# Staging of the late expert weight loads around the last attention output, with the router-column fill and the expert loop that depend on them

A Trainium2 kernel in raw Bass, reviewed for correctness before it was run.

## The reference

~~~python
import numpy as np
import jax
import jax.numpy as jnp
def _softmax(x, axis=-1):
    return jax.nn.softmax(x, axis=axis)
def _gelu(x):
    return jax.nn.gelu(x, approximate=True)
def _silu(x):
    return jax.nn.silu(x)
def _sigmoid(x):
    return jax.nn.sigmoid(x)
def _layernorm(x, axis=-1, eps=1e-05):
    m = jnp.mean(x, axis=axis, keepdims=True)
    v = jnp.var(x, axis=axis, keepdims=True)
    return (x - m) / jnp.sqrt(v + eps)
def _scatter_add(tgt, idx, src, axis=0):
    return tgt.at[idx].add(src)
def _segment_sum(src, seg, n):
    return jax.ops.segment_sum(src, seg, n)
kernel_name = 'mk_adaln_d1_jaxref_r8_c9245c'
def setup_inputs(seed: int=0):
    np.random.seed(seed)
    _w = jnp.asarray
    def _L0_attn_setup():
        import jax, jax.numpy as jnp
        import numpy as np
        HEAD_NUM = 16
        ROPE_BASE = 10000.0
        def _rotate_half(x):
            x_even = x[..., ::2]
            x_odd = x[..., 1::2]
            return jnp.stack((-x_odd, x_even), axis=-1).reshape(x.shape)
        def _rope_cos_sin(seq_len, head_dim):
            half = head_dim // 2
            inv_freq = 1.0 / ROPE_BASE ** (jnp.arange(half, dtype=jnp.float32) / half)
            t = jnp.arange(seq_len, dtype=jnp.float32)
            freqs = t[:, None] * inv_freq[None, :]
            cos = jnp.repeat(jnp.cos(freqs), 2, axis=-1)
            sin = jnp.repeat(jnp.sin(freqs), 2, axis=-1)
            return (cos, sin)
        key = jax.random.key(seed)
        ks = jax.random.split(key, 9)
        B, S, H = (2, 256, 256)
        std = 1.0 / np.sqrt(H)
        return {'x': jax.random.normal(ks[0], (B, S, H), jnp.float32), 'Wq': jax.random.normal(ks[1], (H, H), jnp.float32) * std, 'bq': jax.random.normal(ks[2], (H,), jnp.float32) * std, 'Wk': jax.random.normal(ks[3], (H, H), jnp.float32) * std, 'bk': jax.random.normal(ks[4], (H,), jnp.float32) * std, 'Wv': jax.random.normal(ks[5], (H, H), jnp.float32) * std, 'bv': jax.random.normal(ks[6], (H,), jnp.float32) * std, 'Wo': jax.random.normal(ks[7], (H, H), jnp.float32) * std, 'bo': jax.random.normal(ks[8], (H,), jnp.float32) * std}
    _L0_attn_in = _L0_attn_setup()
    def _L0_ffn_setup():
        import jax, jax.numpy as jnp
        import numpy as np
        TOP_K = 8
        CAPACITY = 128
        key = jax.random.key(seed)
        k1, k2, k3, k4 = jax.random.split(key, 4)
        B, S, H, E, I = (2, 128, 256, 64, 96)
        hidden_states = jax.random.normal(k1, (B, S, H), dtype=jnp.float32)
        router_weight = jax.random.normal(k2, (E, H), dtype=jnp.float32) * 0.02
        gate_up_proj = jax.random.normal(k3, (E, H, 2 * I), dtype=jnp.float32) * 0.02
        down_proj = jax.random.normal(k4, (E, I, H), dtype=jnp.float32) * 0.02
        return {'hidden_states': hidden_states, 'router_weight': router_weight, 'gate_up_proj': gate_up_proj, 'down_proj': down_proj}
    _L0_ffn_in = _L0_ffn_setup()
    _L0_c = _w((lambda *s: np.random.randn(*s).astype(np.float32) * 0.05)(4, 256))
    _L0_wmod = _w((lambda *s: np.random.randn(*s).astype(np.float32) * 0.05)(256, 6 * 256) * 256 ** (-0.5))
    _d = {'L0_attn_x': _L0_attn_in['x'], 'L0_attn_Wq': _L0_attn_in['Wq'], 'L0_attn_bq': _L0_attn_in['bq'], 'L0_attn_Wk': _L0_attn_in['Wk'], 'L0_attn_bk': _L0_attn_in['bk'], 'L0_attn_Wv': _L0_attn_in['Wv'], 'L0_attn_bv': _L0_attn_in['bv'], 'L0_attn_Wo': _L0_attn_in['Wo'], 'L0_attn_bo': _L0_attn_in['bo'], 'L0_ffn_router_weight': _L0_ffn_in['router_weight'], 'L0_ffn_gate_up_proj': _L0_ffn_in['gate_up_proj'], 'L0_ffn_down_proj': _L0_ffn_in['down_proj'], 'L0_c': _L0_c, 'L0_wmod': _L0_wmod}
    _x0 = _d['L0_attn_x']
    _d['L0_attn_x'] = jax.random.normal(jax.random.fold_in(jax.random.key(seed), 1), (4, 256, 256), dtype=_x0.dtype)
    del _x0
    return _d
def reference(L0_attn_x, L0_attn_Wq, L0_attn_bq, L0_attn_Wk, L0_attn_bk, L0_attn_Wv, L0_attn_bv, L0_attn_Wo, L0_attn_bo, L0_ffn_router_weight, L0_ffn_gate_up_proj, L0_ffn_down_proj, L0_c, L0_wmod):
    def _L0_attn_ref(x, Wq, bq, Wk, bk, Wv, bv, Wo, bo):
        import jax, jax.numpy as jnp
        import numpy as np
        HEAD_NUM = 16
        ROPE_BASE = 10000.0
        def _rotate_half(x):
            x_even = x[..., ::2]
            x_odd = x[..., 1::2]
            return jnp.stack((-x_odd, x_even), axis=-1).reshape(x.shape)
        def _rope_cos_sin(seq_len, head_dim):
            half = head_dim // 2
            inv_freq = 1.0 / ROPE_BASE ** (jnp.arange(half, dtype=jnp.float32) / half)
            t = jnp.arange(seq_len, dtype=jnp.float32)
            freqs = t[:, None] * inv_freq[None, :]
            cos = jnp.repeat(jnp.cos(freqs), 2, axis=-1)
            sin = jnp.repeat(jnp.sin(freqs), 2, axis=-1)
            return (cos, sin)
        B, S, H = x.shape
        nh = HEAD_NUM
        d = H // nh
        scale = jnp.float32(np.sqrt(d))
        def proj(W, b):
            y = x @ W.T + b
            return y.reshape(B, S, nh, d).transpose(0, 2, 1, 3)
        Q = proj(Wq, bq)
        K = proj(Wk, bk)
        V = proj(Wv, bv)
        cos, sin = _rope_cos_sin(S, d)
        Q = Q * cos + _rotate_half(Q) * sin
        K = K * cos + _rotate_half(K) * sin
        scores = jnp.einsum('bhqd,bhkd->bhqk', Q, K) / scale
        causal = jnp.tril(jnp.ones((S, S), dtype=bool))
        scores = jnp.where(causal, scores, jnp.float32(-jnp.inf))
        attn = jax.nn.softmax(scores, axis=-1)
        out = jnp.einsum('bhqk,bhkd->bhqd', attn, V)
        out = out.transpose(0, 2, 1, 3).reshape(B, S, H)
        return out @ Wo.T + bo
    def _L0_ffn_ref(hidden_states, router_weight, gate_up_proj, down_proj):
        import jax, jax.numpy as jnp
        import numpy as np
        TOP_K = 8
        CAPACITY = 128
        B, S, H = hidden_states.shape
        E = router_weight.shape[0]
        K, C = (TOP_K, CAPACITY)
        x = hidden_states.reshape(-1, H)
        logits = x @ router_weight.T
        probs = jax.nn.softmax(logits, axis=-1)
        topw, topi = jax.lax.top_k(probs, K)
        topw = topw / jnp.sum(topw, axis=-1, keepdims=True)
        flat_e = topi.reshape(-1)
        oh = jax.nn.one_hot(flat_e, E, dtype=jnp.int32)
        pos = jnp.take_along_axis(jnp.cumsum(oh, axis=0), flat_e[:, None], axis=1)[:, 0] - 1
        x_rep = jnp.repeat(x, K, axis=0)
        xe = jnp.zeros((E, C, H), x.dtype).at[flat_e, pos].set(x_rep, mode='drop')
        gu = jnp.einsum('ech,ehf->ecf', xe, gate_up_proj)
        g, u = jnp.split(gu, 2, axis=-1)
        h = jax.nn.silu(g) * u
        ye = jnp.einsum('eci,eih->ech', h, down_proj)
        valid = pos < C
        y_flat = jnp.where(valid[:, None], ye[flat_e, jnp.minimum(pos, C - 1)], 0.0)
        y = jnp.sum(y_flat.reshape(-1, K, H) * topw.reshape(-1, K)[..., None], axis=1)
        return y.reshape(B, S, H)
    x = L0_attn_x
    mod = (_silu(L0_c) @ L0_wmod).reshape(L0_c.shape[0], 6, 1, -1)
    sa, ca, ga, sb, cb, gb = (mod[:, 0], mod[:, 1], mod[:, 2], mod[:, 3], mod[:, 4], mod[:, 5])
    ga = (2 * (ga >= 0) - 1) * jnp.maximum(jnp.abs(ga), 0.25)
    gb = (2 * (gb >= 0) - 1) * jnp.maximum(jnp.abs(gb), 0.25)
    h = _layernorm(x, axis=-1) * (1 + ca) + sa
    x = x + ga * _L0_attn_ref(h, L0_attn_Wq, L0_attn_bq, L0_attn_Wk, L0_attn_bk, L0_attn_Wv, L0_attn_bv, L0_attn_Wo, L0_attn_bo)
    h = _layernorm(x, axis=-1) * (1 + cb) + sb
    x = x + gb * _L0_ffn_ref(h, L0_ffn_router_weight, L0_ffn_gate_up_proj, L0_ffn_down_proj)
    return x
_drawn_inputs = setup_inputs
def setup_inputs(seed=0):
    import zlib
    import numpy as np
    out = dict(_drawn_inputs(seed))
    spreads = {}
    factors = {'L0_attn_bq': 8.0,
     'L0_attn_bk': 8.0,
     'L0_attn_bv': 3.63,
     'L0_attn_bo': 3.779,
     'L0_ffn_router_weight': 8.0,
     'L0_ffn_gate_up_proj': 8.0,
     'L0_ffn_down_proj': 8.0}
    for name, (base, spread) in spreads.items():
        noise = np.random.default_rng([zlib.crc32(name.encode()), seed]).standard_normal(out[name].shape)
        drawn = base * np.exp(spread * noise) if base else spread * noise
        out[name] = jnp.asarray(drawn.astype(out[name].dtype))
    for name, factor in factors.items():
        out[name] = (out[name] * factor).astype(out[name].dtype)
    return out
~~~

## The kernel before

This version passed the check below.

Parts that the change does not touch are left out, as marked.

~~~python
import concourse.bass as bass
from concourse import mybir
from contextlib import ExitStack
def adaln_moe_program(nc, x, wqkvT, bias, woT, routerT, gate_up, down, cond, wmod,
                      rope, consts, token_ids, token_row, code_row, out):
    FP32, BF16, FP16 = mybir.dt.float32, mybir.dt.bfloat16, mybir.dt.float16
    I32, U32 = mybir.dt.int32, mybir.dt.uint32
    ACT, ALU, AX = mybir.ActivationFunctionType, mybir.AluOpType, mybir.AxisListType
    B, S, H = x.shape
    P = 128
    TPB = S // P
    HC = H // P
    NH = 16
    D = H // NH
    E, _, GU = gate_up.shape
    I = GU // 2
    K = 8
    CAP = 128
    TOK = B * S
    SLOTS = E * CAP
    ROW = H + 4
    NACC = 3
    RING = 16
    NPICK = 9
    FIRST = 5
    ADDED = E - NPICK
    ACCROWS = TOK + CAP
    EW = HC * (GU + 1) + H
    EARLY = 32
    GRP = 8
    SCALE = 1.0 / float(D) ** 0.5
    EPS = 1e-5
    FAR = -3.0e38
    BIGSLOT = 2 * SLOTS
    slot_rows = nc.dram_tensor("slot_rows", [SLOTS, ROW], FP32, kind="Internal").ap()
    sums = [nc.dram_tensor(f"sum{a}", [ACCROWS, H], FP32, kind="Internal").ap() for a in range(NACC)]
    mod_dram = nc.dram_tensor("mod_rows", [B, 2 * H], FP32, kind="Internal").ap()
    ctx = ExitStack()
    with ctx:
        def sb(name, shape, dt=FP32):
            return ctx.enter_context(nc.sbuf_tensor(name, shape, dt))
        def sem(name):
            return ctx.enter_context(nc.semaphore(name))
# ... lines 44 to 53 left out
        NXE = 8
# ... lines 55 to 61 left out
                w = n * (2 if dt in (BF16, FP16) else 4) // 4
                v = whole[0:parts, cur[0]:cur[0] + w]
                cur[0] += w
                assert cur[0] <= limit
                v = v if dt == FP32 else v.bitcast(dt)
                names = "abcde"[:len(shape)]
                if len(shape) == 1:
                    return v
                return v.rearrange("p (" + " ".join(names) + ") -> p " + " ".join(names), **dict(zip(names, shape)))
            return take
        ffn = region(stage, 0, stage.shape[1])
        xe = ffn([NXE, ROW])
        xeT = ffn([2, HC * CAP])
        tanhg = ffn([2, I])
        hid0 = ffn([2, I])
        hid = ffn([2, I])
        hidT = ffn([2, CAP], parts=I)
        gatew = ffn([NXE])
        meta = ffn([4, E])
        ye_more = ffn([5, H])
        first_token = ffn([2, FIRST])
        SC = TPB * S - P
        scratch = region(arena, EARLY * EW, E * EW)
        probT = scratch([2, 4 * SC])
        v_aug = scratch([TPB, NH, 32])
        qT = scratch([NH // 2, S], FP16)
        att_sb = scratch([2, 512])
        att_tok = scratch([TPB, H])
        attT = scratch([HC, S])
        rope2 = scratch([2 * H])
        wo_sb = scratch([HC, H])
        gaB = scratch([B, H])
        h2T = scratch([HC, S])
        gates = scratch([B, 2 * HC])
        mod_t = scratch([2, B, 2 * HC])
        mod_rows = scratch([P], parts=B * 2 * HC)
        h1T = scratch([HC, S])
        xn = scratch([TPB, H])
        rope1 = scratch([TPB, 2 * H])
        q_split = scratch([TPB, NH, 4, D], FP16)
        k_split = scratch([TPB, NH, 4, D], FP16)
        wqkv_sb = scratch([HC, 3 * H])
        AFTER_PV = 7
        AFTER_QK = 16
        ANYTIME = 25
        before = region(arena, EARLY * EW, EARLY * EW + 2 * 4 * SC)
        wmod_sb = before([HC, 6 * H])
        at = EARLY * EW + 2 * 4 * SC + TPB * NH * 32
        before = region(arena, at, at + NH * S // 4)
        bias_p = before([3, P], BF16, parts=4 * H // P)
        at += NH * S // 4
        before = region(arena, at, at + 8 * H)
        bias_f = before([2, P], parts=4 * H // P)
        early = region(stage, 0, stage.shape[1])
        rope_sb = sb("rope_sb", [P, TPB, 2, D])
        kz = sb("kz", [P, NH, S], FP16)
        kz_part = [kz[:, 2 * n:2 * n + 2, :].bitcast(FP32).rearrange("p a d -> p (a d)") for n in range(8)]
        ye_ring = [ye_more[:, n, :] for n in range(5)] + kz_part[4:8] + kz_part[0:4]
        ones_at = kz[:, 0:8, :].bitcast(FP32).rearrange("p a d -> p (a d)")
        own_slots = ones_at[:, 0:FIRST * CAP].rearrange("p (e c) -> p e c", c=CAP)
        own_meta = ones_at[:, FIRST * CAP:FIRST * CAP + 3]
        code_table = (kz[:, 8:16, :].bitcast(FP32).rearrange("p a d -> p (a d)")[:, 0:FIRST * CAP]
                      .rearrange("p (e c) -> p e c", c=CAP))
        ye_ring += [rows[:, t, 0:H] for t in range(TPB)] + [zero_row[:, 0:H]]
        sent = early([2, TPB, ROW])
        sent_idx = early([2, TPB, K], U32)
        rows2 = early([TPB, ROW])
        slot_idx2 = early([TPB, K], U32)
        ident16 = early([P], FP16)
        identb = early([P], BF16)
        maskb = early([P], BF16)
        maskTb = early([P], BF16)
        prefixb = early([P], BF16)
# ... lines 135 to 149 left out
        negr = early([TPB, NH])
        neg2 = early([TPB, P // NH, NH], BF16)
        negT = early([S], BF16)
        rden = sb("rden", [P, TPB, NH])
        logit = early([TPB, E])
        logit_rep = early([TPB, E])
        top8 = sb("top8", [P, TPB, K])
        exp8 = sb("exp8", [P, TPB, K])
        sum8 = sb("sum8", [P, TPB])
        sel = early([TPB, E], BF16)
        seen = early([TPB + 1, E], BF16)
        code = early([2, TPB, E])
        code8 = sb("code8", [P, TPB, K])
        slot_idx = sb("slot_idx", [P, TPB, K], U32)
        bank = [ctx.enter_context(nc.psum_tensor(f"bank{i}", [P, 512], FP32)) for i in range(8)]
        bank16 = [b[:, :].bitcast(FP16) for b in bank]
        bankb = [b[:, :].bitcast(BF16) for b in bank]
        s_c = sem("consts_loaded")
        s_rt = sem("rope_and_tokens_loaded")
        s_m = sem("wmod_loaded")
        s_x0 = sem("first_x_loaded")
        s_x = sem("x_loaded")
        s_w2 = sem("wo_and_router_loaded")
        s_w = sem("attn_weights_loaded")
        s_bias = sem("bias_loaded")
        s_b3 = sem("bias3_moved")
        s_md = sem("mod_stored")
        s_mb = sem("mod_broadcast")
        s_ew = sem("early_experts_loaded")
        s_lw = [sem(f"late_experts_loaded{n}") for n in range(3)]
        s_fill = sem("slots_filled")
        s_zero = sem("zero_row_ready")
        vch = sem("vector_chain")
        ach = sem("scalar_chain")
        gch = sem("gpsimd_chain")
        g_csts = sem("consts_converted")
        g_zv = sem("v_zeroed")
        s_ct = sem("cond_loaded")
        s_m0 = sem("wmod_front_loaded")
        a_tanh = sem("tanh_cond")
        v_silu = sem("silu_ready")
        p_mod = sem("mod_in_banks")
        a_mod = sem("mod_rows_copied")
        v_mod = sem("mod_columns_ready")
        p_modR = sem("mod_rows_in_bank")
        a_stat = sem("statistics_of_batch")
        p_modT = sem("modT_in_bank")
        v_modT = sem("modT_ready")
        g_bias = sem("bias_split")
        v_var1 = sem("variance1_ready")
        a_rs1 = sem("rstd1_guess")
        v_xn = sem("xn_ready")
        p_xnT = sem("xnT_in_bank")
        a_h1T = sem("h1T_ready")
        p_qkv = sem("qk_in_bank")
        p_v = sem("v_in_bank")
        v_rope = sem("rope_ready")
        a_hi = sem("high_parts_ready")
        v_split = sem("split_ready")
# ... lines 209 to 212 left out
        p_s1 = sem("scores_for_max")
        v_max = sem("max_taken")
        v_neg = sem("neg_max_split")
        p_negT = sem("neg_max_T")
        a_negT = sem("neg_max_T_ready")
# ... lines 218 to 224 left out
        a_attT = sem("attT_ready")
        p_o = sem("o_proj_done")
        v_x2 = sem("x2_variance")
        a_rs2 = sem("rstd2_guess")
# ... lines 229 to 273 left out
        part = arena[:, 0:NACC * B * TPB * H].rearrange("p (a b t h) -> p a b t h", a=NACC, b=B, t=TPB)
        late = region(arena, NACC * B * TPB * H, EARLY * EW)
        token_sb = late([TOK], FP16)
        picked = late([NPICK, TOK], BF16)
# ... lines 278 to 289 left out
        ALL = range(TPB)
# ... lines 291 to 321 left out
        def _(sp):
# ... lines 323 to 337 left out
            sp.dma_start(wmod_sb[:, :, 2 * H:], wm[:, :, 2 * H:]).then_inc(s_m, 16)
            sp.dma_start(wo_sb, woT.rearrange("(k p) n -> p k n", p=P)).then_inc(s_w2, 16)
            sp.dma_start(router_sb[:, :, :], routerT.rearrange("(k p) n -> p k n", p=P)).then_inc(s_w2, 16)
            def load_experts(e0, n, s):
                some = bass.ds(e0, n)
                for k in range(HC):
                    sp.dma_start(expert_w[:, some, k * (GU + 1):k * (GU + 1) + GU],
                                 gate_up[some, k * P:(k + 1) * P, :].rearrange("e p f -> p e f")).then_inc(s, 16)
                sp.dma_start(expert_w[0:I, some, HC * (GU + 1):EW],
                             down[some, :, :].rearrange("e i h -> i e h")).then_inc(s, 16)
            sp.wait_ge(s_zero, 1)
            def fill_slots(n):
                sp.dma_start(slot_rows[n * 1024:(n + 1) * 1024, :].rearrange("(e c) r -> c e r", c=CAP),
                             zero_row[:, None, :].broadcast_to([P, 8, ROW])).then_inc(s_fill, 16)
            for n in range(2):
                fill_slots(n)
            sp.wait_ge(a_mod, 1)
            sp.dma_start(mod_dram.rearrange("b (n p) -> (b n) p", p=P), mod_rows[:, :]).then_inc(s_md, 16)
            sp.wait_ge(s_md, 16)
            sp.dma_start(gaB, mod_dram[None, :, H:2 * H].broadcast_to([P, B, H])).then_inc(s_mb, 16)
            sp.dma_start(gbB[:, :, :], mod_dram[None, :, 0:H].broadcast_to([P, B, H])).then_inc(s_mb, 16)
            for n in range(2, 8):
                fill_slots(n)
            for a in range(NACC):
                sp.dma_start(sums[a].rearrange("(n p) h -> p n h", p=P),
                             zero_row[:, None, 0:H].broadcast_to([P, ACCROWS // P, H])).then_inc(s_fill, 16)
            for e0 in range(0, EARLY, GRP):
                load_experts(e0, GRP, s_ew)
            load_experts(EARLY + ANYTIME, E - EARLY - ANYTIME, s_ew)
            sp.wait_ge(p_qkT, 4 * B)
            load_experts(EARLY + AFTER_QK, ANYTIME - AFTER_QK, s_lw[0])
            sp.wait_ge(p_pv, 4 * B + 4)
            sp.dma_start(code_table, code_row.rearrange("o (e c) -> o e c", c=CAP).broadcast_to([P, FIRST, CAP])).then_inc(s_cr, 16)
            load_experts(EARLY, AFTER_PV, s_lw[1])
            sp.wait_ge(v_slot, B * TPB)
            sp.wait_ge(g_scat, 16 * K * (B * TPB - 1))
            def load_slots(i, j, first):
                e = GRP * i + j
                if not first:
                    sp.wait_ge(v_meta, e - GRP + 1)
                    sp.wait_ge(p_xeT, e - GRP + 1)
                sp.dma_start(xe[:, j, :], slot_rows.rearrange("(e c) r -> c e r", c=CAP)[:, e, :]).then_inc(xe_ld[j], 16)
            for j in range(GRP):
                if j == FIRST:
                    load_experts(EARLY + AFTER_PV, AFTER_QK - AFTER_PV, s_lw[2])
                    sp.wait_ge(g_last, 16 * K)
                load_slots(0, j, True)
            def load_eight(i):
                for j in range(GRP):
                    load_slots(i, j, False)
            with sp.Fori(1, 6) as i:
                load_eight(i)
            sp.dma_start(token_sb, token_row.broadcast_to([P, TOK])).then_inc(s_tr, 16)
            with sp.Fori(6, E // GRP) as i:
                load_eight(i)
            for a in fold_order:
                sp.wait_ge(added[a], 16 * adds_before(ADDED, a))
                for b in range(B):
                    sp.dma_start(part[:, a, b, :, :],
                                 sums[a][b * S:(b + 1) * S, :].rearrange("(t p) h -> p t h", p=P)
                                 ).then_inc(sum_ld[a][b], 16)
            for b in range(B):
                sp.wait_ge(v_out, b + 1)
                sp.dma_start(out[b].rearrange("(t p) h -> p t h", p=P), x_sb[:, bass.ts(b, TPB), :]).then_inc(s_out, 16)
            sp.wait_ge(s_out, 16 * B)
        @block.gpsimd
        def _(pool):
            link, clear = linker(pool, gch)
            nc.gpsimd.memset(ones3, 1.0)
            pool.wait_ge(s_bias, 16)
            link(nc.gpsimd.tensor_copy(bias_p[:, 0, :], bias_f[:, 0, :]))
            link(nc.gpsimd.tensor_tensor(bias_f[:, 1, :], bias_f[:, 0, :], bias_p[:, 0, :], ALU.subtract))
            link(nc.gpsimd.tensor_copy(bias_p[:, 1, :], bias_f[:, 1, :]))
            link(nc.gpsimd.tensor_tensor(bias_f[:, 0, :], bias_f[:, 1, :], bias_p[:, 1, :], ALU.subtract))
            nc.gpsimd.tensor_copy(bias_p[:, 2, :], bias_f[:, 0, :]).then_inc(g_bias, 1)
            link(nc.gpsimd.memset(zero_row[:, :], 0.0))
            pool.wait_ge(s_rt, 32)
            nc.gpsimd.tensor_copy(zero_row[:, H + 2:H + 3].bitcast(I32), tok[:, B * TPB:B * TPB + 1]).then_inc(s_zero, 1)
            def fresh_rows(b):
                r = rows_of(b)
                nc.gpsimd.memset(r[:, :, H + 3:H + 4], 0.0)
                return nc.gpsimd.tensor_copy(r[:, :, H + 2:H + 3].bitcast(I32),
                                             tok[:, TPB * b:TPB * (b + 1)].rearrange("p (t o) -> p t o", o=1))
            fresh_rows(B - 2)
            fresh_rows(0).then_inc(g_free, 1)
            pool.wait_ge(v_xn, 1)
            nc.gpsimd.memset(kz[:, :, :].bitcast(FP32), 0.0)
            pool.wait_ge(s_c, 16)
            nc.gpsimd.tensor_copy(ident16, ident)
            nc.gpsimd.memset(v_aug, 0.0).then_inc(g_zv, 1)
            pool.wait_ge(g_zv, 1)
            nc.gpsimd.memset(v_aug[:, :, :, D:D + 1], 1.0)
            nc.gpsimd.tensor_copy(identb, ident)
            nc.gpsimd.tensor_copy(maskb, cst[:, P:2 * P]).then_inc(g_csts, 1)
            nc.gpsimd.tensor_copy(maskTb, cst[:, 2 * P:3 * P])
            nc.gpsimd.tensor_copy(prefixb, cst[:, 3 * P:4 * P])
            nc.gpsimd.tensor_copy(pickb[:, :, :], cst[:, 4 * P:4 * P + NH, None].broadcast_to([P, NH, P])).then_inc(g_csts, 1)
            pool.wait_ge(s_w2, 32)
            def router_columns(e0, e1):
                for k in range(HC):
                    c = k * (GU + 1) + GU
                    nc.gpsimd.tensor_copy(expert_w[:, e0:e1, c:c + 1],
                                          router_sb[:, k, e0:e1].rearrange("p (e o) -> p e o", o=1)).then_inc(g_rcol, 1)
            router_columns(0, EARLY)
            pool.wait_ge(s_fill, 16 * (8 + NACC))
            def beside_last_attention(n):
                c = B - 1
                if n == 1:
                    pool.wait_ge(v_neg, B + 1)
                elif n in (2, 3, 4, 5, 6, 7, 8, 9):
                    pool.wait_ge(p_s2, 12 * c + 3 + n)
                elif n == 10:
                    pool.wait_ge(p_pv, 4 * c + 8)
                elif n == 12:
                    pool.wait_ge(p_attT, B + 1)
                elif n == 14:
                    pool.wait_ge(p_o, B + 1)
            def beside(b, n):
                c = b + 1
                it = b + 2
                if n in (1, 2, 3):
                    pool.wait_ge(p_s2, 12 * c + 5 + 2 * n)
                elif n == 4:
                    pool.wait_ge(p_pv, 4 * c + 4)
                elif n == 5:
                    pool.wait_ge(p_attq, TPB * c + TPB)
                elif n == 6:
                    pool.wait_ge(p_s1, 12 * it + 1)
                elif n == 7:
                    pool.wait_ge(v_max, 12 * it + 2)
                elif n == 8:
                    pool.wait_ge(p_s1, 12 * it + 3)
                elif n == 9:
                    pool.wait_ge(v_x2, it)
                elif n == 10:
                    pool.wait_ge(v_nm, it)
                elif n == 11:
                    pool.wait_ge(p_h2T, it)
                elif n == 12:
                    pool.wait_ge(v_max, 12 * it + 7)
                elif n == 13:
                    pool.wait_ge(p_log, it)
                elif n == 14:
                    pool.wait_ge(v_sel, it)
                elif n == 15:
                    pool.wait_ge(v_max, 12 * it + 10)
            def scatter(b):
                src, idx = rows_of(b), slots_of(b)
                wait_rows_free(pool, b)
                pool.wait_ge(a_rows, b + 1)
                if b < B - 2:
                    pool.wait_ge(v_slot, TPB * (b + 1))
                    nc.gpsimd.tensor_copy(sent_idx[:, b, :, :], idx[:, :, :])
                    nc.gpsimd.tensor_copy(sent[:, b, :, :], src[:, :, :]).then_inc(g_sent, 1)
                    pool.wait_ge(g_sent, b + 1)
                    src, idx = sent[:, b, :, :], sent_idx[:, b, :, :]
                for t in range(TPB):
                    if b == B - 1:
                        pool.wait_ge(a_rows, B + t)
                    pool.wait_ge(v_slot, TPB * b + t + 1)
                    for k in range(K):
                        if b < B - 2:
                            beside(b, K * t + k)
                        elif b == B - 2:
                            beside_last_attention(K * t + k)
                        pool.indirect_dma_start(
                            slot_rows, bass.IndirectOffsetOnAxis(ap=idx[:, t, k:k + 1], axis=0),
                            src[:, t, :], None, bounds_check=SLOTS - 1,
                            oob_is_err=False).then_inc(g_last if (b, t) == (B - 1, TPB - 1) else g_scat, 16)
                        if b < B - 2 and (t, k) == (0, 0):
                            fresh_rows((1, B - 1)[b]).then_inc(g_free, 1)
            for b in range(B):
                scatter(b)
            for n in range(3):
                pool.wait_ge(s_lw[n], 16 * 3)
            router_columns(EARLY, E)
            def add_expert(e):
                a = sum_of(e)
                pool.wait_ge(v_ye, e + 1)
                where = bass.IndirectOffsetOnAxis(ap=meta[:, 2, e:e + 1].bitcast(U32), axis=0)
                if adds_before(e, a):
                    pool.wait_ge(added[a], 16 * adds_before(e, a))
                    pool.indirect_dma_start(sums[a], where, ye_ring[e % RING], None, bounds_check=ACCROWS - 1,
                                            oob_is_err=True, compute_op=ALU.add).then_inc(added[a], 16)
                else:
                    pool.indirect_dma_start(sums[a], where, ye_ring[e % RING], None, bounds_check=ACCROWS - 1,
                                            oob_is_err=True).then_inc(added[a], 16)
            for e in range(ADDED):
                add_expert(e)
        @block.scalar
        def _(act):
            link, clear = linker(act, ach)
            act.wait_ge(s_ct, 16)
            nc.scalar.activation(condT[:, 1, :, :], condT[:, 0, :, :], ACT.Tanh, scale=0.5).then_inc(a_tanh, 1)
            nc.scalar.preload_act_table_set("natural_log_exp_and_others")
            def rstd_guess(rs):
                link(nc.scalar.activation(rs[:, 1, :], rs[:, 0, :], ACT.Ln))
                return nc.scalar.activation(rs[:, 2, :], rs[:, 1, :], ACT.Exp, scale=-0.5)
            act.wait_ge(v_var1, 1)
            rstd_guess(rs1[:, :, 0:TPB]).then_inc(a_rs1, 1)
            act.wait_ge(v_modT, 1)
            def front(it):
                act.wait_ge(p_xnT, it + 1)
                for k in range(HC):
# ... lines 542 to 648 left out
            def one_round(it, more):
# ... lines 650 to 667 left out
                else:
# ... lines 669 to 671 left out
                    last_negs(1)
            with act.Fori(1, B - 1) as it:
                clear()
                one_round(it, True)
            clear()
            one_round(B - 1, False)
            for n in range(4, 7):
                last_exp(n)
# ... lines 680 to 696 left out
            nc.scalar.preload_act_table_set("exp_and_others")
            def expert_steps(i, j, first, last):
                s = GRP * i + j
                if not last:
# ... lines 701 to 721 left out
            for j in range(GRP):
                expert_steps(0, j, True, False)
            with act.Fori(1, E // GRP - 1) as i:
                for j in range(GRP):
                    expert_steps(i, j, False, False)
            def high_of_own(e):
                n, q = e - ADDED, e % GRP
# ... lines 729 to 736 left out
            for s in range(E - GRP, E + 4):
                if s < E + 3:
                    expert_steps(s // GRP, s % GRP, False, s >= E)
                if ADDED <= s - 3 < E:
                    high_of_own(s - 3)
# ... lines 742 to 744 left out
        def _(pe):
# ... lines 746 to 780 left out
            def qkv(it, t, what=(0, 1)):
                pe.wait_ge(a_h1T, HC * (it + 1))
                for n in what:
                    dst, c0, c1 = ((bank[1 + t][:, :], 0, 2 * H), (bank[3][:, t * H:(t + 1) * H], 2 * H, 3 * H))[n]
                    for k in range(HC):
                        mm(dst, h1T[:, k, t * P:(t + 1) * P], wqkv_sb[:, k, c0:c1], start=k == 0, stop=False)
                    if isinstance(it, int) and it == 0 and t == 0:
                        pe.wait_ge(s_b3, 48)
                    mm(dst, ones3, bias3[:, c0:c1], start=False, stop=True).then_inc((p_qkv, p_v)[n], 1)
            def split_transposes(it, t):
                pe.wait_ge(v_split, TPB * it + t + 1)
# ... lines 792 to 798 left out
            def scores_for_max(it, n0, n1, b):
                for n in range(n0, n1):
# ... lines 801 to 806 left out
                    if n >= 3:
                        pe.wait_ge(v_max, 12 * it + n - 2)
                    w = (qt + 1) * P
                    view = bk[:, 0:len(heads) * w].rearrange("p (h k) -> p h k", k=w)
                    mm(view[:, :, w - P:w], identb, maskb[:, None, :].broadcast_to([P, len(heads), P]),
                       start=True, stop=False, skip_group_check=True)
                    for i, h in enumerate(heads):
                        last = mm(view[:, i, :], qT[:, h // 2, qt * P:(qt + 1) * P], kz[:, h, 0:w],
                                  start=False, stop=i == len(heads) - 1, skip_group_check=True)
                    last.then_inc(p_s1, 1)
            def neg_transposes(it):
                pe.wait_ge(v_neg, it + 1)
                if not isinstance(it, int) or it > 0:
                    pe.wait_ge(a_rows, it)
# ... lines 821 to 824 left out
            def attend(b):
# ... lines 826 to 841 left out
                for g in range(4):
                    for heads, kt in ((groups[g][0:2], 0), (groups[g][2:4], 0), (groups[g], 1)):
# ... lines 844 to 848 left out
                        mm(view[:, :, 0:P], identb, maskTb[:, None, :].broadcast_to([P, len(heads), P]),
                           start=True, stop=False, skip_group_check=True)
                        for i, h in enumerate(heads):
                            mm(view[:, i, :], kz[:, h, kt * P:(kt + 1) * P], qT[:, h // 2, kt * P:S],
                               start=False, stop=False, skip_group_check=True)
                            last = mm(view[:, i, :], pickb[:, h, :], negT[:, kt * P:S],
                                      start=False, stop=i == len(heads) - 1, skip_group_check=True)
                        last.then_inc(p_s2, 1)
                        n += 1
# ... lines 858 to 874 left out
            def o_proj(ts, n, alt):
                pe.wait_ge(a_attT, n)
                for t in ts:
                    dst = back_bank("o", alt)[:, t * H:(t + 1) * H]
                    for k in range(HC):
                        mm(dst, attT[:, k, t * P:(t + 1) * P], wo_sb[:, k, :], start=k == 0, stop=False)
                    last = mm(dst, ones3, bias3[:, 3 * H:4 * H], start=False, stop=True)
                last.then_inc(p_o, 1)
            def h2_transposes(b, ts, n, alt):
                for t in ts:
# ... lines 885 to 902 left out
            def ranks(ts, n, alt):
                pe.wait_ge(v_sel, n)
                for t in ts:
                    dst = back_bank("router", alt)[:, 256 + t * E:256 + (t + 1) * E]
                    mm(dst, prefixb, sel[:, t, :], start=True, stop=False)
                    last = mm(dst, onesb, seen[:, t, :], start=False, stop=True)
                last.then_inc(p_cum, 1)
            def one_round(it):
# ... lines 911 to 934 left out
            def last_scores(n):
# ... lines 936 to 941 left out
                if t == kt:
                    mm(view, identb, maskTb[:, None, :].broadcast_to([P, 4, P]),
                       start=True, stop=False, skip_group_check=True)
                for i, h in enumerate(groups[g]):
                    mm(view[:, i, :], kz[:, h, kt * P:(kt + 1) * P], qT[:, h // 2, t * P:(t + 1) * P],
                       start=t != kt and i == 0, stop=False, skip_group_check=True)
                    last = mm(view[:, i, :], pickb[:, h, :], negT[:, t * P:(t + 1) * P],
                              start=False, stop=i == 3, skip_group_check=True)
                last.then_inc(p_s2, 1)
            def last_values(t, g):
# ... lines 952 to 964 left out
            def last_neg_transposes(t):
                pe.wait_ge(v_neg, B + t)
                if t == 1:
                    pe.wait_ge(a_rows, B - 1)
# ... lines 969 to 1027 left out
            pe.wait_ge(a_mod, 1)
            with pe.Fori(1, B - 1) as it:
                one_round(it)
            last_round()
# ... lines 1032 to 1063 left out
            pe.wait_ge(g_rcol, HC)
            pe.wait_ge(s_ew, 16 * 3 * (EARLY // GRP + 1))
            def expert_steps(i, j, first, last_):
                s = GRP * i + j
                if not last_:
# ... lines 1069 to 1073 left out
                    for k in range(HC):
                        dst = bank[j % 2][:, k * CAP:(k + 1) * CAP]
                        if first and j < FIRST:
                            mm(dst, xe[:, j, k * P:(k + 1) * P], ident, start=True, stop=False)
                            mm(dst, rows[:, TPB - 1, k * P:(k + 1) * P], own_slots[:, j, :], start=False, stop=True)
                        else:
                            last = nc.tensor.transpose(dst, xe[:, j, k * P:(k + 1) * P], ident)
# ... lines 1081 to 1085 left out
                    pe.wait_ge(a_xeT, s)
                    if not (first and j < 3):
                        pe.wait_ge(v_hid, s - 2)
                        pe.wait_ge(a_w, s - 2)
                    for k in range(HC):
                        last = mm(bank[2 + q % 2][:, 0:GU + 1], xeT[:, q % 2, k * CAP:(k + 1) * CAP],
                                  expert_w[:, s - 1, k * (GU + 1):(k + 1) * (GU + 1)], start=k == 0, stop=k == HC - 1)
                    last.then_inc(p_gu, 1)
                if not (first and j < 2) and not (last_ and j > 1):
                    q = (j - 2) % GRP
                    pe.wait_ge(v_hid, s - 1)
                    if not (first and j < 4):
                        pe.wait_ge(a_hidT, s - 3)
                    nc.tensor.transpose(bank[4 + q % 2][0:I, 0:CAP], hid[:, q % 2, :], ident).then_inc(p_hidT, 1)
                if not (first and j < 3):
                    q = (j - 3) % GRP
                    pe.wait_ge(a_hidT, s - 2)
                    if not (first and j < 5):
                        pe.wait_ge(v_ye, s - 4)
                    mm(bank[6 + q % 2][:, 0:H], hidT[:, q % 2, :], expert_w[0:I, s - 3, HC * (GU + 1):EW],
                       start=True, stop=True).then_inc(p_ye, 1)
            for j in range(GRP):
                expert_steps(0, j, True, False)
            with pe.Fori(1, EARLY // GRP) as i:
                for j in range(GRP):
                    expert_steps(i, j, False, False)
            pe.wait_ge(g_rcol, 2 * HC)
            for n in range(3):
                pe.wait_ge(s_lw[n], 16 * 3)
            with pe.Fori(EARLY // GRP, E // GRP) as i:
                for j in range(GRP):
                    expert_steps(i, j, False, False)
            for j in range(3):
                expert_steps(E // GRP, j, False, True)
            pe.wait_ge(v_pick, NPICK)
            pe.wait_ge(a_xeT, E)
            pe.wait_ge(v_hid, E)
            for b in range(B):
                for t in range(TPB):
                    dst = bank[b][:, t * H:(t + 1) * H]
                    of = b * S + t * P
                    for n in range(NPICK):
                        if (b, t) == (0, 0):
                            pe.wait_ge(v_low, n + 1)
                        for y in (own_high, own_mid, own_low):
                            last = mm(dst, picked[:, n, of:of + P], y[:, n, :], start=n == 0 and y is own_high,
                                      stop=n == NPICK - 1 and y is own_low)
                last.then_inc(p_late, 1)
        @block.vector
        def _(dve):
            link, clear = linker(dve, vch)
            V = nc.vector
            V.memset(onesb, 1.0).then_inc(v_ones, 1)
            dve.wait_ge(a_tanh, 1)
            link(V.scalar_tensor_tensor(condT[:, 2, :, :], condT[:, 1, :, :], 1.0, condT[:, 0, :, :], ALU.add, ALU.mult))
            V.tensor_scalar(condT[:, 3, :, :], condT[:, 2, :, :], 0.5, None, ALU.mult).then_inc(v_silu, 1)
            def statistics(n0, n1):
                for n in range(n0, n1):
                    link(V.bn_stats(stats[:, n, :], x_sb[:, n, :]))
# ... lines 1145 to 1205 left out
            def maxima(it, n0, n1):
                for n in range(n0, n1):
# ... lines 1208 to 1212 left out
                    h0 = par + 8 * half + 2 * i0
                    V.tensor_reduce(rmax[:, qt, h0:h0 + 2 * nh - 1:2], src, AX.X, ALU.max).then_inc(v_max, 1)
            def split_maxima(it, ts=range(TPB)):
                dve.wait_ge(v_max, 12 * it + (12 if ts[-1] else 4))
                a = slice(ts[0], ts[-1] + 1)
                link(V.tensor_scalar(negr[:, a, :], rmax[:, a, :], -1.0, None, ALU.mult))
                link(V.tensor_copy(neg2[:, a, 0, :], negr[:, a, :]))
                V.tensor_tensor(neg2[:, a, 1, :], negr[:, a, :], neg2[:, a, 0, :], ALU.subtract).then_inc(v_neg, 1)
            def attention_out(b, ts, banks):
                for t in ts:
# ... lines 1223 to 1229 left out
            def residual(b, ts, n, alt):
                dve.wait_ge(p_o, n)
                dve.wait_ge(s_mb, 32)
                for_all = tiles(ts)
# ... lines 1234 to 1326 left out
            def one_round(it, more):
# ... lines 1328 to 1350 left out
                else:
# ... lines 1352 to 1354 left out
                    split_maxima(it, (1,))
            with dve.Fori(1, B - 1) as it:
                clear()
                one_round(it, True)
            clear()
            one_round(B - 1, False)
            clear()
            attention_out(B - 1, (0,), (1, 5))
# ... lines 1363 to 1375 left out
            V.tensor_scalar(own_meta[:, 2:3], tok[:, B * TPB - 1:B * TPB], 1.0, None, ALU.add).then_inc(v_own, 1)
            def expert_steps(s):
                j, first, last_ = s % GRP, s < GRP, s >= E
                own = s - 3 >= ADDED
# ... lines 1380 to 1444 left out
            for s in range(E + 4):
                if s < E and s % RING == 0:
                    clear()
                if s < E + 3:
                    expert_steps(s)
                if ADDED <= s - 1 < E:
                    gate_of_own(s - 1)
# ... lines 1452 to 1469 left out
def kernel(**inputs):
    import numpy as np
    import concourse.bacc as bacc
    from concourse.bass_utils import run_bass_kernel_spmd
    a = {n.removeprefix("L0_"): np.asarray(v) for n, v in inputs.items()}
    f32 = np.float32
    B, S, H = a["attn_x"].shape
    D, P, E, CAP = 16, 128, a["ffn_router_weight"].shape[0], 128
# ... lines 1478 to 1509 left out
    }
    nc = bacc.Bacc("TRN2", target_bir_lowering=False, num_devices=1)
    args = [nc.dram_tensor(f"in_{n}", v.shape, mybir.dt.from_np(v.dtype), kind="ExternalInput").ap()
            for n, v in arrays.items()]
    args.append(nc.dram_tensor("out_y", (B, S, H), mybir.dt.float32, kind="ExternalOutput").ap())
# ... lines 1515 to 1518 left out
~~~

## The change

The expert weights that share the arena with attention scratch are fetched in smaller groups, each as soon as its bytes are free. Experts 39 to 42 now load once the last output projection is done, and experts 43 to 47 load behind the first reloaded slot rows, so the first slot loads no longer queue behind one large weight transfer. The GpSimd engine fills the late router columns without waiting for the weights, and TensorE waits for the last group only before the trip that needs it. One pacing wait between scatters is also moved slightly earlier.

~~~diff
--- before.py
+++ after.py
@@ -87,10 +87,10 @@
         qT = scratch([NH // 2, S], FP16)
         att_sb = scratch([2, 512])
         att_tok = scratch([TPB, H])
         attT = scratch([HC, S])
+        wo_sb = scratch([HC, H])
         rope2 = scratch([2 * H])
-        wo_sb = scratch([HC, H])
         gaB = scratch([B, H])
         h2T = scratch([HC, S])
         gates = scratch([B, 2 * HC])
         mod_t = scratch([2, B, 2 * HC])
@@ -101,8 +101,9 @@
         q_split = scratch([TPB, NH, 4, D], FP16)
         k_split = scratch([TPB, NH, 4, D], FP16)
         wqkv_sb = scratch([HC, 3 * H])
         AFTER_PV = 7
+        AFTER_O = 11
         AFTER_QK = 16
         ANYTIME = 25
         before = region(arena, EARLY * EW, EARLY * EW + 2 * 4 * SC)
         wmod_sb = before([HC, 6 * H])
@@ -175,9 +176,9 @@
         s_b3 = sem("bias3_moved")
         s_md = sem("mod_stored")
         s_mb = sem("mod_broadcast")
         s_ew = sem("early_experts_loaded")
-        s_lw = [sem(f"late_experts_loaded{n}") for n in range(3)]
+        s_lw = [sem(f"late_experts_loaded{n}") for n in range(4)]
         s_fill = sem("slots_filled")
         s_zero = sem("zero_row_ready")
         vch = sem("vector_chain")
         ach = sem("scalar_chain")
@@ -368,8 +369,10 @@
             load_experts(EARLY + AFTER_QK, ANYTIME - AFTER_QK, s_lw[0])
             sp.wait_ge(p_pv, 4 * B + 4)
             sp.dma_start(code_table, code_row.rearrange("o (e c) -> o e c", c=CAP).broadcast_to([P, FIRST, CAP])).then_inc(s_cr, 16)
             load_experts(EARLY, AFTER_PV, s_lw[1])
+            sp.wait_ge(p_o, B + 1)
+            load_experts(EARLY + AFTER_PV, AFTER_O - AFTER_PV, s_lw[2])
             sp.wait_ge(v_slot, B * TPB)
             sp.wait_ge(g_scat, 16 * K * (B * TPB - 1))
             def load_slots(i, j, first):
                 e = GRP * i + j
@@ -378,15 +381,17 @@
                     sp.wait_ge(p_xeT, e - GRP + 1)
                 sp.dma_start(xe[:, j, :], slot_rows.rearrange("(e c) r -> c e r", c=CAP)[:, e, :]).then_inc(xe_ld[j], 16)
             for j in range(GRP):
                 if j == FIRST:
-                    load_experts(EARLY + AFTER_PV, AFTER_QK - AFTER_PV, s_lw[2])
                     sp.wait_ge(g_last, 16 * K)
                 load_slots(0, j, True)
-            def load_eight(i):
+            def load_eight(i, weights_behind=None):
                 for j in range(GRP):
                     load_slots(i, j, False)
-            with sp.Fori(1, 6) as i:
+                    if j == weights_behind:
+                        load_experts(EARLY + AFTER_O, AFTER_QK - AFTER_O, s_lw[3])
+            load_eight(1, 3)
+            with sp.Fori(2, 6) as i:
                 load_eight(i)
             sp.dma_start(token_sb, token_row.broadcast_to([P, TOK])).then_inc(s_tr, 16)
             with sp.Fori(6, E // GRP) as i:
                 load_eight(i)
@@ -442,9 +447,9 @@
             pool.wait_ge(s_fill, 16 * (8 + NACC))
             def beside_last_attention(n):
                 c = B - 1
                 if n == 1:
-                    pool.wait_ge(v_neg, B + 1)
+                    pool.wait_ge(v_max, 12 * c + 12)
                 elif n in (2, 3, 4, 5, 6, 7, 8, 9):
                     pool.wait_ge(p_s2, 12 * c + 3 + n)
                 elif n == 10:
                     pool.wait_ge(p_pv, 4 * c + 8)
@@ -507,10 +512,8 @@
                         if b < B - 2 and (t, k) == (0, 0):
                             fresh_rows((1, B - 1)[b]).then_inc(g_free, 1)
             for b in range(B):
                 scatter(b)
-            for n in range(3):
-                pool.wait_ge(s_lw[n], 16 * 3)
             router_columns(EARLY, E)
             def add_expert(e):
                 a = sum_of(e)
                 pool.wait_ge(v_ye, e + 1)
@@ -1111,9 +1114,12 @@
                     expert_steps(i, j, False, False)
             pe.wait_ge(g_rcol, 2 * HC)
             for n in range(3):
                 pe.wait_ge(s_lw[n], 16 * 3)
-            with pe.Fori(EARLY // GRP, E // GRP) as i:
+            for j in range(GRP):
+                expert_steps(EARLY // GRP, j, False, False)
+            pe.wait_ge(s_lw[3], 16 * 3)
+            with pe.Fori(EARLY // GRP + 1, E // GRP) as i:
                 for j in range(GRP):
                     expert_steps(i, j, False, False)
             for j in range(3):
                 expert_steps(E // GRP, j, False, True)
~~~

## The check

The check is the build for the chip, then a run in the instruction-level simulator with its race detector on. The run must end, and the outputs must be finite and agree with the reference within bounds. The ways it can end:

A. it passes
B. a data race: two accesses to the same memory (SBUF, PSUM or DRAM) that nothing orders, a PSUM bank conflict among them
C. a semaphore race: a wait that different increments can meet, or an increment or clear that is not ordered with a wait and can change what the wait sees
D. deadlock or hang: instructions wait on each other for ever, whether the build finds the cycle, the simulator stops, or the run times out
E. NaN or inf turns up in an output or on the way
F. wrong values: finite, but they differ from the reference by more than the check allows
G. a read of memory that was never written or still holds another tile's data, or an access out of bounds
H. the build refuses the kernel: no space, an operand or instruction that the hardware rules do not allow, or a check of the builder such as low-precision accumulation
I. the chip stops the program with an error

## The review, before the run

**Arena overlap, the riskiest part.** EW = 2·193 + 256 = 642 words. Offsets from `EARLY * EW`:
- probT 0–3072, v_aug to 4096, qT to 5120
- att_sb to 6144, att_tok to 6656, attT to 7168
- wo_sb to 7680 and rope2 to 8192 (these two swapped)
- gaB to 9216, h2T to 9728, small modulation buffers to 9904, h1T to 10416

The new early load, `load_experts(EARLY + AFTER_PV, AFTER_O - AFTER_PV, s_lw[2])`, covers words 4494–7062. That is the tail of qT, att_sb, att_tok and most of attT. It stops short of wo_sb and rope2.

It runs after `sp.wait_ge(p_o, B + 1)`. One increment per full batch and two for the split last batch give B−1+2 = B+1. The pool's existing n == 14 wait uses the same total. The last o_proj follows `a_attT`, so on the shown code the score, transpose and projection reads precede it.

The doubt is a hidden DVE use of att_tok or att_sb as a temporary in `residual` or the second normalisation, after `p_o`. Those lines are not shown. rope2 holds [TPB, H] words, sits away from rope1, and 12 experts (7704) would have cut into it. This suggests that rope2 is the late temporary and that the boundary was chosen around it.

**Second late load.** Experts 43–47 cover 7062–10272: the attT tail, wo_sb, rope2, gaB, h2T, the modulation buffers and most of h1T. SP has by then passed `v_slot`, `g_scat` and `g_last`. This is stronger than the old order, which lacked `g_last`.

**Overlays after the swap.** wmod_sb takes 0–3072, bias_p lies in qT, and bias_f's region ends at 7168. None reaches wo_sb or rope2. Total scratch is 15536 words, below 25·642 = 16050.

**Router columns without the `s_lw` waits.** The pool writes columns 192 and 385 of each expert. The DMAs write 0–191, 193–384 and 386–641, so the bytes are disjoint. The passing version already ran `router_columns(0, EARLY)` unordered with the `s_ew` loads, and never waited on `s_ew` for experts 57–63.

Against the scratch readers, the pool has waited `v_slot` up to B·TPB and `a_rows` up to B+1. Through DVE's waits on the router and rank matmuls, these cover PE, ACT and DVE. gaB and the mod_rows read are covered through `s_mb`, which SP issues after `s_md`.

**TensorE.** Experts 32–38 are on `s_lw[1]`, 39–42 on `s_lw[2]`, 43–47 on `s_lw[3]`, 48–56 on `s_lw[0]`, and 57–63 on `s_ew`. There is no gap. Each `s_lw` receives three DMAs, 48, and the waits ask for 16·3.

The unrolled trip runs steps 32–39, whose gate/up reads reach expert 38. The `s_lw[3]` wait precedes step 40; expert 43 is first read at step 44. `g_rcol` still totals 2·HC. The helper already took static indices at both ends.

**SP loop and deadlock.** `load_eight(1, 3)` plus `Fori(2, 6)` covers the same trips as `Fori(1, 6)`. The fifth group needs `v_meta` and `p_xeT` only up to 4 before it is issued, and PE reaches those with early experts. The `p_o` wait depends on nothing SP issues later. The token_sb load keeps its place after trip 5.

**Pacing wait.** `v_max` ends at 12·(B−1)+12, produced by DVE before the final `split_maxima`. The wait can be met, and no visible buffer relied on `v_neg` there.

**Other checks.** `add_expert` may start sooner, but it still waits for `v_ye`, for `s_fill` earlier in pool order, and for `added`. One more semaphore is needed; the Trainium skill's overview page gives 256 per core. Apart from the swap of `wo_sb` and `rope2`, arithmetic and layouts do not change.

Least trusted place: the `p_o` gate in front of words 4494–7062, because the DVE back end is partly hidden.

A 0.88, B 0.07, C 0.01, D 0.01, E 0.005, F 0.01, G 0.005, H 0.005, I 0.005

Forecast: A.

## The result

The version passed the check. It also gave the right result on a Trainium2 chip.

## An earlier try

An earlier version of this change deadlocked:

~~~text
DeadlockException: Deadlock detected!
simulate(): machine quiescent with 5 timeline(s) still parked — deadlock:
  core 0 I-1402: parked on SemWait { wait: SyncWait { sync_type: semaphore, id: 195, ant_name: Some("xeT_in_bank"), wait_mode: sem_ge_reg, wait_value: None, wait_reg: Some("Activation_tmp_1398") }, receive_overhead_ns: 4 }
  core 0 I-3342: parked on SemWait { wait: SyncWait { sync_type: semaphore, id: 115, ant_name: Some("late_experts_loaded3"), wait_mode: sem_ge_imm, wait_value: Some(240), wait_reg: None }, receive_overhead_ns: 12 }
  core 0 I-4962: parked on SemWait { wait: SyncWait { sync_type: semaphore, id: 199, ant_name: Some("gate_weight_ready"), wait_mode: sem_ge_imm, wait_value: Some(40), wait_reg: None }, receive_overhead_ns: 11 }
  core 0 I-5374: parked on SemWait { wait: SyncWait { sync_type: semaphore, id: 195, ant_name: Some("xeT_in_bank"), wait_mode: sem_ge_reg, wait_value: None, wait_reg: Some("SP_tmp_252") }, receive_overhead_ns: 0 }
  core 0 I-848: parked on SemWait { wait: SyncWait { sync_type: semaphore, id: 204, ant_name: Some("expert_out_ready"), wait_mode: sem_ge_imm, wait_value: Some(38), wait_reg: None }, receive_overhead_ns: 8 }
[cut]
~~~

From that version to this one:

~~~diff
--- before.py
+++ after.py
@@ -1111,19 +1111,19 @@
                 expert_steps(0, j, True, False)
             with pe.Fori(1, EARLY // GRP) as i:
                 for j in range(GRP):
                     expert_steps(i, j, False, False)
             pe.wait_ge(g_rcol, 2 * HC)
             for n in range(3):
                 pe.wait_ge(s_lw[n], 16 * 3)
             for j in range(GRP):
                 expert_steps(EARLY // GRP, j, False, False)
-            pe.wait_ge(s_lw[3], 16 * 3 * (AFTER_QK - AFTER_O))
+            pe.wait_ge(s_lw[3], 16 * 3)
             with pe.Fori(EARLY // GRP + 1, E // GRP) as i:
                 for j in range(GRP):
                     expert_steps(i, j, False, False)
             for j in range(3):
                 expert_steps(E // GRP, j, False, True)
             pe.wait_ge(v_pick, NPICK)
             pe.wait_ge(a_xeT, E)
             pe.wait_ge(v_hid, E)
             for b in range(B):
~~~

## Which parts matter

Each of these was run through the same check:

- the change without its part at lines 179 to 372 (from `s_lw = [sem(f"late_experts_loaded{n}") for n in range(3)]`) of the kernel before: was refused by the build ("IndexError: list index out of range /   line 1519, in kernel: adaln_moe_program(nc, *args) /   line 322, in adaln_moe_program: @block.sync")
- the change without its part at lines 446 to 446 (from `pool.wait_ge(v_neg, B + 1)`) of the kernel before: passed the check
- the change without its part at lines 511 to 1115 (from `for n in range(3):`) of the kernel before: passed the check

## Why

**The count that decided it.** `s_lw[3]` is raised by a single call, `load_experts(EARLY + AFTER_O, AFTER_QK - AFTER_O, s_lw[3])`. That call issues HC = 2 gate/up transfers and one down transfer, each adding 16, however many experts it moves. The total is 48, and this version waits for `16 * 3`.

The earlier try waited for `16 * 3 * (AFTER_QK - AFTER_O)`, which is 48·5 = 240. That one line is the whole difference between the two versions. Its report shows a wait parked on `late_experts_loaded3` for 240.

In code order, TensorE's wait stands after the unrolled trip of steps 32–39 and before step 40. SP issues the load in the static call `load_eight(1, 3)`, after slot load 11. SP is parked on a register-valued `xeT_in_bank` wait, so it is inside a later loop and is past that load. TensorE therefore holds everything up, waiting for increments that nobody will issue, and SP waits for TensorE's next transposes.

The wait on `expert_out_ready` for 38 fits. Step 39 multiplies out expert `s - 3` = 36, so 37 outputs exist and expert 37's never comes.

**No cycle with the right count.** Slot loads 8–11 need `v_meta` and `p_xeT` of at most 4. Those counts come from the first expert steps, long before TensorE's `s_lw` waits. The `p_o` wait on SP also stands before the first slot load.

**Early reuse of scratch.** Experts 39–42 occupy words 7·642 = 4494 to 11·642 = 7062 of the late area: the tail of `qT`, `att_sb`, `att_tok` and most of `attT`. SP first executes `sp.wait_ge(p_o, B + 1)`, and the projection that raises `p_o` is the reader of `attT`. The run with the race detector on reported no race with a later user.

Both `wo_sb` and `rope2` start at or past word 7168, in the old order and in the new. With 11 experts the swap is therefore not what keeps this load safe. A boundary of 12 would end at 7704 and overwrite `wo_sb` and the first 24 words of `rope2`; whether that fails was not run.

**Second reuse.** Experts 43–47 take words 7062–10272. By then SP has passed `v_slot`, `g_scat` and `g_last`.

**Router columns.** Columns 192 and 385 lie outside the bytes the weight transfers write. The removed waits also ordered the pool after attention, but its own pacing still does that: in `beside_last_attention` it waits for `p_s2` up to 48, `p_pv` 20, `p_attT` B+1 and `p_o` B+1. `scatter(B - 1)` then waits for `v_slot` up to B·TPB. The run without the part at lines 511 to 1115 restores the pool waits and passes as well, so the check accepts either form.

**What that same run leaves open.** It also removes the only wait on `s_lw[3]`. SP still loads experts 43–47 on that semaphore, and TensorE first reads expert 43 at step 44. It passed. The wait is therefore not shown necessary by the check. Either the detector counts some other order, such as SP's issue order through the later slot loads, or it does not look at this pair. The evidence does not say which.

**Other parts.** Moving the pacing wait earlier is not needed to pass: keeping `v_neg` there passed. No run without any wait at that place is shown. The refusal with the part at lines 179 to 372 left out is only a missing fourth list entry, and tells nothing about the early load.

## On a chip

The full version gave the right result on a Trainium2 chip. The form without the `s_lw[3]` wait passed the simulator, and no chip run of it is shown.

## The review in hindsight

The forecast was right. The step that decided it was the count: "Each `s_lw` receives three DMAs, 48, and the waits ask for 16·3." The earlier try failed on exactly that number. "The `s_lw[3]` wait precedes step 40; expert 43 is first read at step 44" was right as well, and that wait gives the explicit order that the run with that part left out lacked.

The least trusted place, the `p_o` gate, held. For the router columns the review went through `v_slot` and `a_rows` and then through DVE. The printed waits in `beside_last_attention` on `p_s2`, `p_pv`, `p_attT` and `p_o` give the order of the attention reads more directly.

The review read the boundary of 11 as chosen around `rope2`. Nothing printed confirms or refutes that. With 11 experts the load ends before both `wo_sb` and `rope2` in either order, so the swap does no work there.

## What to carry to other kernels

When a load is split into groups with their own semaphores, count the transfers each call issues rather than the items it moves: here 3 transfers give 48, and a wait scaled by the five experts to 240 parked for ever. Then find, for every group, the wait that stands before its first reader. A pass does not prove that wait necessary or present: the run without any wait on the last group passed too, while the Trainium skill says that only the full semaphore count shows that a transfer's data has landed.
